# Routing with three early whole-tile marks: eight parts per expert, slots computed in three column batches, pad-row scratch moved

A Trainium2 kernel in raw Bass, reviewed for correctness before it was run.

## The reference

~~~python
import numpy as np
import jax
import jax.numpy as jnp
def _softmax(x, axis=-1):
    return jax.nn.softmax(x, axis=axis)
def _gelu(x):
    return jax.nn.gelu(x, approximate=True)
def _silu(x):
    return jax.nn.silu(x)
def _sigmoid(x):
    return jax.nn.sigmoid(x)
def _layernorm(x, axis=-1, eps=1e-05):
    m = jnp.mean(x, axis=axis, keepdims=True)
    v = jnp.var(x, axis=axis, keepdims=True)
    return (x - m) / jnp.sqrt(v + eps)
def _scatter_add(tgt, idx, src, axis=0):
    return tgt.at[idx].add(src)
def _segment_sum(src, seg, n):
    return jax.ops.segment_sum(src, seg, n)
kernel_name = 'mk_prb_d1_jaxref_r8_3d8673'
def setup_inputs(seed: int=0):
    np.random.seed(seed)
    _w = jnp.asarray
    def _L0_attn_setup():
        import jax, jax.numpy as jnp
        import numpy as np
        from jax import lax
        SPLIT = 8
        DIM = 16
        EPS = 1e-05
        def _branch(q, k, v, cw, cb, H_sp, W_sp, Hg, Wg):
            B, N, C = q.shape
            hd = C
            scale = hd ** (-0.5)
            wsz = H_sp * W_sp
            nh, nw = (Hg // H_sp, Wg // W_sp)
            def part(t):
                t = t.reshape(B, nh, H_sp, nw, W_sp, C).transpose(0, 1, 3, 2, 4, 5)
                return t.reshape(-1, wsz, 1, hd).transpose(0, 2, 1, 3)
            vimg = v.reshape(B, nh, H_sp, nw, W_sp, C).transpose(0, 1, 3, 5, 2, 4)
            vimg = vimg.reshape(-1, C, H_sp, W_sp)
            lepe = lax.conv_general_dilated(vimg, cw, (1, 1), [(1, 1), (1, 1)], dimension_numbers=('NCHW', 'OIHW', 'NCHW'), feature_group_count=C)
            lepe = lepe + cb[None, :, None, None]
            lepe = lepe.reshape(-1, 1, hd, wsz).transpose(0, 1, 3, 2)
            vw = vimg.reshape(-1, 1, hd, wsz).transpose(0, 1, 3, 2)
            attn = jax.nn.softmax(part(q) * scale @ jnp.swapaxes(part(k), -1, -2), axis=-1)
            out = attn @ vw + lepe
            out = out.transpose(0, 2, 1, 3).reshape(B, nh, nw, H_sp, W_sp, C)
            out = out.transpose(0, 1, 3, 2, 4, 5).reshape(B, N, C)
            return out
        key = jax.random.key(seed)
        ks = jax.random.split(key, 8)
        B, H, W = (8, 256, 256)
        d = DIM
        h = d // 2
        return {'x': jax.random.normal(ks[0], (B, H, W), jnp.float32), 'qkv_w': jax.random.normal(ks[1], (d, 3 * d), jnp.float32) * d ** (-0.5), 'conv_w0': jax.random.normal(ks[2], (h, 1, 3, 3), jnp.float32) * 0.3, 'conv_b0': jax.random.normal(ks[3], (h,), jnp.float32) * 0.02, 'conv_w1': jax.random.normal(ks[4], (h, 1, 3, 3), jnp.float32) * 0.3, 'conv_b1': jax.random.normal(ks[5], (h,), jnp.float32) * 0.02, 'proj_w': jax.random.normal(ks[6], (d, d), jnp.float32) * d ** (-0.5), 'proj_b': jax.random.normal(ks[7], (d,), jnp.float32) * 0.02, 'ln_w': jnp.ones((d,), jnp.float32), 'ln_b': jnp.zeros((d,), jnp.float32)}
    _L0_attn_in = _L0_attn_setup()
    def _L0_ffn_setup():
        import jax, jax.numpy as jnp
        import numpy as np
        H = 256
        I = 176
        E = 16
        G = 4
        TOPK_GROUP = 2
        TOP_K = 6
        N_SHARED = 2
        SCALE_FACTOR = 2.5
        B, S = (2, 256)
        def _gate(hs_flat, gate_weight, bias):
            T = hs_flat.shape[0]
            logits = hs_flat @ gate_weight.T
            scores = jax.nn.sigmoid(logits)
            scores_for_choice = scores + bias[None, :]
            gs = scores_for_choice.reshape(T, G, E // G)
            group_scores = jnp.sum(jax.lax.top_k(gs, 2)[0], axis=-1)
            _, group_idx = jax.lax.top_k(group_scores, TOPK_GROUP)
            group_mask = jnp.zeros((T, G), scores.dtype).at[jnp.arange(T)[:, None], group_idx].set(1.0)
            score_mask = jnp.repeat(group_mask, E // G, axis=1)
            tmp_scores = jnp.where(score_mask > 0, scores_for_choice, 0.0)
            _, topk_idx = jax.lax.top_k(tmp_scores, TOP_K)
            topk_weight = jnp.take_along_axis(scores, topk_idx, axis=1)
            topk_weight = topk_weight / (jnp.sum(topk_weight, axis=-1, keepdims=True) + 1e-20)
            topk_weight = topk_weight * SCALE_FACTOR
            return (topk_idx, topk_weight)
        key = jax.random.key(seed)
        ks = jax.random.split(key, 8)
        scale = 0.01
        SI = I * N_SHARED
        return {'hidden_states': jax.random.normal(ks[0], (B, S, H), jnp.float32), 'gate_weight': jax.random.uniform(ks[1], (E, H), jnp.float32, -0.05, 0.05), 'e_score_correction_bias': jnp.zeros((E,), jnp.float32), 'gate_proj': jax.random.normal(ks[2], (E, I, H), jnp.float32) * scale, 'up_proj': jax.random.normal(ks[3], (E, I, H), jnp.float32) * scale, 'down_proj': jax.random.normal(ks[4], (E, H, I), jnp.float32) * scale, 'shared_gate_w': jax.random.normal(ks[5], (SI, H), jnp.float32) * scale, 'shared_up_w': jax.random.normal(ks[6], (SI, H), jnp.float32) * scale, 'shared_down_w': jax.random.normal(ks[7], (H, SI), jnp.float32) * scale}
    _L0_ffn_in = _L0_ffn_setup()
    _d = {'L0_attn_x': _L0_attn_in['x'], 'L0_attn_qkv_w': _L0_attn_in['qkv_w'], 'L0_attn_conv_w0': _L0_attn_in['conv_w0'], 'L0_attn_conv_b0': _L0_attn_in['conv_b0'], 'L0_attn_conv_w1': _L0_attn_in['conv_w1'], 'L0_attn_conv_b1': _L0_attn_in['conv_b1'], 'L0_attn_proj_w': _L0_attn_in['proj_w'], 'L0_attn_proj_b': _L0_attn_in['proj_b'], 'L0_attn_ln_w': _L0_attn_in['ln_w'], 'L0_attn_ln_b': _L0_attn_in['ln_b'], 'L0_ffn_gate_weight': _L0_ffn_in['gate_weight'], 'L0_ffn_e_score_correction_bias': _L0_ffn_in['e_score_correction_bias'], 'L0_ffn_gate_proj': _L0_ffn_in['gate_proj'], 'L0_ffn_up_proj': _L0_ffn_in['up_proj'], 'L0_ffn_down_proj': _L0_ffn_in['down_proj'], 'L0_ffn_shared_gate_w': _L0_ffn_in['shared_gate_w'], 'L0_ffn_shared_up_w': _L0_ffn_in['shared_up_w'], 'L0_ffn_shared_down_w': _L0_ffn_in['shared_down_w']}
    _x0 = _d['L0_attn_x']
    _d['L0_attn_x'] = jax.random.normal(jax.random.fold_in(jax.random.key(seed), 1), (2, 1024, 256), dtype=_x0.dtype)
    del _x0
    return _d
def reference(L0_attn_x, L0_attn_qkv_w, L0_attn_conv_w0, L0_attn_conv_b0, L0_attn_conv_w1, L0_attn_conv_b1, L0_attn_proj_w, L0_attn_proj_b, L0_attn_ln_w, L0_attn_ln_b, L0_ffn_gate_weight, L0_ffn_e_score_correction_bias, L0_ffn_gate_proj, L0_ffn_up_proj, L0_ffn_down_proj, L0_ffn_shared_gate_w, L0_ffn_shared_up_w, L0_ffn_shared_down_w):
    def _L0_attn_ref(x, qkv_w, conv_w0, conv_b0, conv_w1, conv_b1, proj_w, proj_b, ln_w, ln_b):
        import jax, jax.numpy as jnp
        import numpy as np
        from jax import lax
        SPLIT = 8
        DIM = 16
        EPS = 1e-05
        def _branch(q, k, v, cw, cb, H_sp, W_sp, Hg, Wg):
            B, N, C = q.shape
            hd = C
            scale = hd ** (-0.5)
            wsz = H_sp * W_sp
            nh, nw = (Hg // H_sp, Wg // W_sp)
            def part(t):
                t = t.reshape(B, nh, H_sp, nw, W_sp, C).transpose(0, 1, 3, 2, 4, 5)
                return t.reshape(-1, wsz, 1, hd).transpose(0, 2, 1, 3)
            vimg = v.reshape(B, nh, H_sp, nw, W_sp, C).transpose(0, 1, 3, 5, 2, 4)
            vimg = vimg.reshape(-1, C, H_sp, W_sp)
            lepe = lax.conv_general_dilated(vimg, cw, (1, 1), [(1, 1), (1, 1)], dimension_numbers=('NCHW', 'OIHW', 'NCHW'), feature_group_count=C)
            lepe = lepe + cb[None, :, None, None]
            lepe = lepe.reshape(-1, 1, hd, wsz).transpose(0, 1, 3, 2)
            vw = vimg.reshape(-1, 1, hd, wsz).transpose(0, 1, 3, 2)
            attn = jax.nn.softmax(part(q) * scale @ jnp.swapaxes(part(k), -1, -2), axis=-1)
            out = attn @ vw + lepe
            out = out.transpose(0, 2, 1, 3).reshape(B, nh, nw, H_sp, W_sp, C)
            out = out.transpose(0, 1, 3, 2, 4, 5).reshape(B, N, C)
            return out
        B, H, W = x.shape
        Hg, Wg = (H // 4, W // 4)
        C = DIM
        tok = x.reshape(B, H * W // C, C)
        qkv = (tok @ qkv_w).reshape(B, -1, 3, C)
        q, k, v = (qkv[:, :, 0], qkv[:, :, 1], qkv[:, :, 2])
        h = C // 2
        x1 = _branch(q[..., :h], k[..., :h], v[..., :h], conv_w0, conv_b0, 1, SPLIT, Hg, Wg)
        x2 = _branch(q[..., h:], k[..., h:], v[..., h:], conv_w1, conv_b1, SPLIT, 1, Hg, Wg)
        att = jnp.concatenate([x1, x2], axis=-1) @ proj_w + proj_b
        mu = att.mean(-1, keepdims=True)
        var = ((att - mu) ** 2).mean(-1, keepdims=True)
        normed = (att - mu) * lax.rsqrt(var + EPS) * ln_w + ln_b
        tok = tok + normed
        return jnp.transpose(tok, (0, 2, 1)).reshape(B, H, W)
    def _L0_ffn_ref(hidden_states, gate_weight, e_score_correction_bias, gate_proj, up_proj, down_proj, shared_gate_w, shared_up_w, shared_down_w):
        import jax, jax.numpy as jnp
        import numpy as np
        H = 256
        I = 176
        E = 16
        G = 4
        TOPK_GROUP = 2
        TOP_K = 6
        N_SHARED = 2
        SCALE_FACTOR = 2.5
        B, S = (2, 256)
        def _gate(hs_flat, gate_weight, bias):
            T = hs_flat.shape[0]
            logits = hs_flat @ gate_weight.T
            scores = jax.nn.sigmoid(logits)
            scores_for_choice = scores + bias[None, :]
            gs = scores_for_choice.reshape(T, G, E // G)
            group_scores = jnp.sum(jax.lax.top_k(gs, 2)[0], axis=-1)
            _, group_idx = jax.lax.top_k(group_scores, TOPK_GROUP)
            group_mask = jnp.zeros((T, G), scores.dtype).at[jnp.arange(T)[:, None], group_idx].set(1.0)
            score_mask = jnp.repeat(group_mask, E // G, axis=1)
            tmp_scores = jnp.where(score_mask > 0, scores_for_choice, 0.0)
            _, topk_idx = jax.lax.top_k(tmp_scores, TOP_K)
            topk_weight = jnp.take_along_axis(scores, topk_idx, axis=1)
            topk_weight = topk_weight / (jnp.sum(topk_weight, axis=-1, keepdims=True) + 1e-20)
            topk_weight = topk_weight * SCALE_FACTOR
            return (topk_idx, topk_weight)
        b, s, h = hidden_states.shape
        hs = hidden_states.reshape(-1, h)
        T = hs.shape[0]
        topk_idx, topk_weight = _gate(hs, gate_weight, e_score_correction_bias)
        comb = jnp.zeros((T, E), hs.dtype).at[jnp.arange(T)[:, None], topk_idx].add(topk_weight)
        out = jnp.zeros_like(hs)
        for e in range(E):
            g = hs @ gate_proj[e].T
            u = hs @ up_proj[e].T
            inter = jax.nn.silu(g) * u
            out = out + comb[:, e:e + 1] * (inter @ down_proj[e].T)
        y = out.reshape(b, s, h)
        sg = hidden_states @ shared_gate_w.T
        su = hidden_states @ shared_up_w.T
        shared_out = jax.nn.silu(sg) * su @ shared_down_w.T
        return y + shared_out
    x = L0_attn_x
    xn = _layernorm(x, axis=-1)
    x = x + _L0_attn_ref(xn, L0_attn_qkv_w, L0_attn_conv_w0, L0_attn_conv_b0, L0_attn_conv_w1, L0_attn_conv_b1, L0_attn_proj_w, L0_attn_proj_b, L0_attn_ln_w, L0_attn_ln_b) + _L0_ffn_ref(xn, L0_ffn_gate_weight, L0_ffn_e_score_correction_bias, L0_ffn_gate_proj, L0_ffn_up_proj, L0_ffn_down_proj, L0_ffn_shared_gate_w, L0_ffn_shared_up_w, L0_ffn_shared_down_w)
    return x
_drawn_inputs = setup_inputs
def setup_inputs(seed=0):
    import zlib
    import numpy as np
    out = dict(_drawn_inputs(seed))
    spreads = {'L0_attn_ln_w': (1.0, 0.2),
     'L0_attn_ln_b': (0.0, 0.1),
     'L0_ffn_e_score_correction_bias': (0.0, 0.8)}
    factors = {'L0_attn_conv_b1': 3.861,
     'L0_attn_proj_b': 2.912,
     'L0_ffn_gate_weight': 8.0,
     'L0_ffn_gate_proj': 8.0,
     'L0_ffn_up_proj': 8.0,
     'L0_ffn_down_proj': 8.0,
     'L0_ffn_shared_gate_w': 8.0,
     'L0_ffn_shared_up_w': 8.0,
     'L0_ffn_shared_down_w': 8.0,
     'L0_attn_conv_b0': 3.847}
    for name, (base, spread) in spreads.items():
        noise = np.random.default_rng([zlib.crc32(name.encode()), seed]).standard_normal(out[name].shape)
        drawn = base * np.exp(spread * noise) if base else spread * noise
        out[name] = jnp.asarray(drawn.astype(out[name].dtype))
    for name, factor in factors.items():
        out[name] = (out[name] * factor).astype(out[name].dtype)
    return out
~~~

## The kernel before

This version passed the check below.

Parts that the change does not touch are left out, as marked.

~~~python
from contextlib import ExitStack
import concourse.bass as bass
from concourse import mybir
F32 = mybir.dt.float32
F32R = mybir.dt.float32r
I32 = mybir.dt.int32
ALU = mybir.AluOpType
ACT = mybir.ActivationFunctionType
AX = mybir.AxisListType
P = 128
B = 2
ROWS = 1024
H = 256
KT = H // P
T = B * ROWS
C = 16
TOK = H // C
WIN = 8
HD = C // 2
NE = 16
TOP = 6
I = 176
HALF = I // 2
SI = 2 * I
NBLK = 4
BT = T // NBLK
TILES = BT // P
SHARED = -(-SI // P)
UNITS = SHARED * NBLK
UP = 2 * KT * P
WTILE = UP + H
LN_EPS = 1e-5
COMBO = 3 * HD * P
NT = T * TOP // P + NE - 1
RT = NT + 1
KEEP = 8
WHOLE_TILES = 4096 - P
REC = KT * 2 * I + 2 * H
XW = H + NE
RING = 7
LEAD = 4
LANES = 6
FLIGHT_AHEAD, FLIGHT = 2, 3
PAIRS = 22
PACED = 40
YRING = 4
WINDOW_OPS = (41, 41, 41, 41)
AHEAD = 11
SENT_BY = 32
MARKS = (5, 9, 12, 14, 15, 16)
PARTS = 7
READY = {0: MARKS[0] * TOP, MARKS[0] * TOP - NE + 1: MARKS[1] * TOP, MARKS[1] * TOP - NE + 1: TOK * TOP}
DONE = {first: min(mark * TOP + NE - 1, NT) for first, mark in zip((0,) + MARKS[1:], MARKS[1:])}
C_QKV, C_PROJ, C_GATE = 0, 3 * C, 4 * C
C_ROW = C_GATE + KT * NE
R_BIAS, R_LNW, R_LNB, R_PB, R_CW, R_CB = 0, NE, NE + C, NE + 2 * C, NE + 3 * C, NE + 3 * C + 6 * HD
CONSTS = C_ROW + R_CB + 1
WARM_UP, KEEP_WARM = 22, 10
VISITS = C // 2
SHARED_NORMS = range(4, VISITS)
LTS = 4
ROWS_AT = 6
QKV_JOBS = B * WIN * 2
EARLY_JOBS = QKV_JOBS // 2
FIRST_JOBS = 6
JOBS_BEHIND = (0, 2, 3, 4, 5)
LO_POOL = 1
SILS = 3
ROUTE_PLAN = {-1: 23, 0: 1, 1: 1, 2: 8, 3: 1, 4: 12}
HEADS_PLAN = {7: 1, 8: 2, 9: 2, 10: 1, 11: 1}
TAIL = NE - 2
XCHUNKS = ((0, 4), (4, 10), (10, 16))
OUT_CHUNKS = ((0, 4), (4, 8), (8, 12), (12, 15), (15, 16))
ATTX_AT = {40: ((0, 0),), 41: ((0, 1),), 42: ((0, 2),), 43: ((0, 3),), 44: ((1, 0),), 45: ((1, 1),), 46: ((1, 2),), 47: ((1, 3),),
           65: ((2, 0),), 66: ((2, 1),), 67: ((2, 2),), 68: ((2, 3),), 84: ((3, 0), (3, 1)), 85: ((3, 2), (3, 3))}
TRANSPOSES_AT = {50: (0,), 51: (1,), 52: (2,), 53: (3,), 54: (4,), 55: (5,), 56: (6,), 57: (7,),
                 87: (8, 9), 88: (10, 11), 89: (12, 13), 90: (14, 15)}
XN_AT = 87
XN_OUT_AT = 32
FULL = T * TOP // P
PADS_AT = 2
PROJECTIONS_AT = {91 + j: (j,) for j in range(8)}
PROJECTION_WEIGHTS_AT = range(85, 89)
NORM_AT = 100
GROUPS = ((0, 3), (3, 6), (6, 9), (9, 12), (12, 14), (14, 15), (15, 16))
WIDE = 3
FETCHES = tuple((first, last, k) for first, last in GROUPS for k in range(TOP))
FEW, PLACES = 4, 7
ADD_AT = {}
for _n in range(24):
    ADD_AT.setdefault(76 + 14 * _n // 9, []).append(_n)
def place_of(n):
    return n % FEW if n < 2 * FEW else n % PLACES
def before_at(n):
    return next((m for m in range(n - 1, -1, -1) if place_of(m) == place_of(n)), None)
def fetched(n):
    return sum(last - first for first, last, _ in (FETCHES[m] for m in range(n + 1) if place_of(m) == place_of(n)))
def quota_until(t):
    return min(sum(WINDOW_OPS) - AHEAD, 7 * min(t, SENT_BY) // 4 + (19 * max(t - SENT_BY, 0) + 9) // 10)
def attention_quota(t):
    return quota_until(t + 1) - quota_until(t)
# ... lines 102 to 119 left out
def build(nc, x, wall, wexp, consts, out):
    ctx = ExitStack()
    with ctx:
        cursor = [16512]
        def at(name, shape, dt=F32, offset=None):
            size = 4
            for n in shape[1:]:
                size *= n
            if offset is None:
                offset = cursor[0]
                cursor[0] += -(-size // 32) * 32
            return nc.alloc_sbuf_tensor_at(name, shape, dt, offset=offset)
        def sem(name):
            return ctx.enter_context(nc.semaphore(name))
        xn_dram = nc.dram_tensor("xn_dram", [T, H], F32).ap()
        xs_dram = nc.dram_tensor("xs_dram", [(NT + 1) * P, XW], F32).ap()
        y_dram = nc.dram_tensor("y_dram", [NT * P, H], F32).ap()
        yacc = at("yacc", [P, TOK * H])
        prod_at = cursor[0]
        prod = at("prod", [P, 2, HD * P])
        upto_c = at("upto_c", [P, NE, TOK], F32R, prod_at + 1792 * 4)
        sc = at("sc", [P, HD * P])
        cst = at("cst", [P, CONSTS])
        ident = at("ident", [P, P])
# ... lines 144 to 204 left out
        ediag = at("ediag", [P, P], F32R)
        whole = at("whole", [P, (len(MARKS) + 1) * NE], I32)
        assert cursor[0] <= after_w, cursor[0] - after_w
        cursor[0] = after_w
        assert cursor[0] <= 229344, cursor[0]
        guA = [ctx.enter_context(nc.psum_tensor(f"gate{i}", [P, BT], F32)) for i in range(2)]
        guB = [ctx.enter_context(nc.psum_tensor(f"up{i}", [P, BT], F32)) for i in range(2)]
        ps_y = ctx.enter_context(nc.psum_tensor("ps_y", [P, TILES * H], F32))
        misc = [ctx.enter_context(nc.psum_tensor(f"misc{i}", [P, 512], F32)) for i in range(2)]
        x_in = [sem(f"x_in{i}") for i in range(len(XCHUNKS))]
        cst_in, xn_out = sem("cst_in"), sem("xn_out")
        tail_zeros, pads_ok, pad_zeros = sem("tail_zeros"), sem("pads_ok"), sem("pad_zeros")
        xn_in, out_sp, out_act, w_in, tail_in = sem("xn_in"), sem("out_sp"), sem("out_act"), sem("w_in"), sem("tail_in")
        raw_in = [sem(f"raw_in{i}") for i in range(SHARED)]
        sent = [sem(f"sent{i}") for i in range(LANES)]
        xg_in = [sem(f"xg_in{i}") for i in range(RING)]
        put = [sem(f"put{i}") for i in range(YRING)]
        got = [sem(f"got{i}") for i in range(PLACES)]
        added = sem("added")
        masks, zeros, gen, stat = sem("masks"), sem("zeros"), sem("gen"), sem("stat")
        rstd_ok, shift_ok, xn_ok, xn_odd = sem("rstd_ok"), sem("shift_ok"), sem("xn_ok"), sem("xn_odd")
        proj_ok, gw_ok, blk_ok, tp, hi_ok, lo_ok = sem("proj_ok"), sem("gw_ok"), sem("blk_ok"), sem("tp"), sem("hi_ok"), sem("lo_ok")
        lt_ps, lt_sb, both_ok, logit_ps, sig_ok = sem("lt_ps"), sem("lt_sb"), sem("both_ok"), sem("logit_ps"), sem("sig_ok")
        qkv_ps, qkv_ok, qkv_odd = sem("qkv_ps"), sem("qkv_ok"), sem("qkv_odd")
        tables, tri_ok, sel_ok, prefix_ps, ediag_ok, erow_ps, rows_ok = (
            sem("tables"), sem("tri_ok"), sem("sel_ok"), sem("prefix_ps"), sem("ediag_ok"), sem("erow_ps"), sem("rows_ok"))
        slots_ok, weights_ok, norm_ok = sem("slots_ok"), sem("weights_ok"), sem("norm_ok")
        wsplit_hi, wsplit_lo = sem("wsplit_hi"), sem("wsplit_lo")
        g_ps, u_ps, sil_ok, m_ok, ihi_ok, ilo_ok, ilo_dve = (
            sem("g_ps"), sem("u_ps"), sem("sil_ok"), sem("m_ok"), sem("ihi_ok"), sem("ilo_ok"), sem("ilo_dve"))
        d_ok, y_ok = sem("d_ok"), sem("y_ok")
        first_ps, second_ps, xt_sb, gate_ok, mid_ok, it_sb, y_sb = (
            sem("first_ps"), sem("second_ps"), sem("xt_sb"), sem("gate_ok"), sem("mid_ok"), sem("it_sb"), sem("y_sb"))
        step, sub_ok, exp_ok, att_ok, attx_ok = sem("step"), sem("sub_ok"), sem("exp_ok"), sem("att_ok"), sem("attx_ok")
        at_ps, at_sb, z_ps, z_sb, sq_ok = sem("at_ps"), sem("at_sb"), sem("z_ps"), sem("z_sb"), sem("sq_ok")
        var_ok, dev_ok = sem("var_ok"), sem("dev_ok")
        row = cst[:, C_ROW:CONSTS]
        begins = sc[:, 0:5 * (PARTS + 1) * NE].rearrange("p (n e) -> p n e", n=5)
        seg = sc[:, HD * P - TOK * NE:]
        begins_left = sc[:, 5 * (PARTS + 1) * NE:HD * P - TOK * NE]
        xw = xrow[:, :].rearrange("p (c w) -> p c w", w=XW)
        attT = qkv[:, 0:4096].rearrange("p (m h r) -> p m h r", h=2, m=16)
        Z = qkv[:, 4096:8192]
        xn2 = qkv[:, 8192:12288]
        SC, VAL, PAIR, GS, GR, BEAT, EIGHT, SUM, ONE, TWO = 0, 256, 512, 896, 960, 1024, 1280, 1408, 1536, 1792
        MORE, SAME, COUNT = 512, 768, 1024
        prodf = prod[:, :, :].rearrange("p a b -> p (a b)")
        def area(a, n):
            return prodf[:, a:a + n]
        def ce(a):
            return area(a, 256).rearrange("p (c e) -> p c e", e=NE)
        def lane_runs():
            return [(slice(32 * a + b, 32 * a + 32, 2), b, slice(a, 64, 4)) for a in range(4) for b in range(B)]
        def by_lane(table, b, r):
            return table[ROWS * b:ROWS * (b + 1), :].rearrange("(c r) w -> r c w", c=C)[r]
        places = [gat[:, i, :] for i in range(FEW - 1)] + [spare[:, :], sc[:, 0:WIDE * H]] + [prod[:, i, H:H + WIDE * H] for i in range(2)]
        def bank(n):
            return (misc[1][:, :], ps_y[:, 0:2 * H], ps_y[:, 2 * H:4 * H])[n % 3]
        def normed(engine, n):
            both = sum(m in SHARED_NORMS for m in range(n + 1))
            engine.wait_ge(xn_ok, 2 * (n + 1) - both)
            if n in SHARED_NORMS:
                engine.wait_ge(xn_odd, both)
        def lt_bank(n):
            return (guA[0], guA[1], guB[0], guB[1])[n % LTS][0:2 * NE, 0:2 * P]
        def job_bank(n):
            if FIRST_JOBS <= n < EARLY_JOBS:
                return misc[1][:, :]
            if n < FIRST_JOBS:
                return (misc[1][:, :], ps_y[:, 0:2 * H], ps_y[:, 2 * H:4 * H])[n % 3]
            return (misc[1][:, :], misc[0][:, :], ps_y[:, 0:2 * H], ps_y[:, 2 * H:4 * H])[n % 4]
        def qkv_home(bt, i, jh, br):
            c0 = (bt * 2 + br) * COMBO
            home = qkv[:, c0:c0 + COMBO].rearrange("p (t d k) -> p t d k", t=3, d=HD)
            if br == 0:
                return home[:, :, :, i * 16 + jh * 8:i * 16 + jh * 8 + 8]
# ... lines 281 to 283 left out
        def landed(engine, lanes, n):
            for i, lane in enumerate(lanes):
                if len(range(i, n, LANES)):
                    engine.wait_ge(lane, 16 * len(range(i, n, LANES)))
        def zero_tiles(engine, t0, t1, done):
            engine.dma_start(xs_dram[t0 * P:t1 * P, :].rearrange("(t p) w -> p t w", p=P),
                             zrow[:, :].unsqueeze(1).to_broadcast([P, t1 - t0, XW])).then_inc(done, 16)
        def zero_pads(engine, queue, quads):
# ... lines 292 to 294 left out
            for e in quads:
                queue.load(regs, pad_row[0:1, e:e + 4])
                for reg in regs:
                    row0 = queue.snap(reg, min_val=0, max_val=NT * P)
                    engine.dma_start(xs_dram[bass.ds(row0, P), :], zrow[:, :]).then_inc(pad_zeros, 16)
        def zeros_left(engine):
            engine.wait_ge(tail_zeros, 16)
            engine.wait_ge(pad_zeros, 16 * NE)
        def load_x(engine, n, b_of):
            c0, c1 = XCHUNKS[n]
            for run, b, r in lane_runs():
                if b == b_of:
                    engine.dma_start(yacc[run, c0 * H:c1 * H].rearrange("p (c w) -> p c w", w=H),
                                     x[b].rearrange("(c r) w -> r c w", c=C)[r, c0:c1, :]).then_inc(x_in[n], 16)
        def store_out(engine, i, b, done):
            c0, c1 = OUT_CHUNKS[i]
            engine.wait_ge(norm_ok, (c1 - 1) // TILES + 1)
            engine.wait_ge(added, TOP * sum(first < c1 for first, _ in GROUPS))
            for run, b_of, r in lane_runs():
                if b_of == b:
                    engine.dma_start(out[b].rearrange("(c r) w -> r c w", c=C)[r, c0:c1, :],
                                     yacc[run, c0 * H:c1 * H].rearrange("p (c w) -> p c w", w=H)).then_inc(done, 16)
        block = ctx.enter_context(nc.Block())
        @block.sync
        def _(sp):
            for n in range(len(XCHUNKS)):
                load_x(sp, n, 0)
                if n == 1:
# ... lines 323 to 325 left out
            sp.wait_ge(zeros, 1)
            zero_tiles(sp, FULL, NT + 1, tail_zeros)
            for e in range(TAIL):
                sp.dma_start(wrec[:, e * REC:(e + 1) * REC], wexp[:, e * REC:(e + 1) * REC]).then_inc(w_in, 16)
# ... lines 330 to 337 left out
            def load_tile(t):
                if t in READY:
                    landed(sp, sent, READY[t])
                if t >= RING:
                    sp.wait_ge(mid_ok, t - RING + 1)
# ... lines 343 to 346 left out
            for t in range(LEAD):
                load_tile(t)
            for t in range(NT + 3):
                if t + LEAD < NT:
                    load_tile(t + LEAD)
                if t >= 3:
# ... lines 353 to 362 left out
            for i in range(len(OUT_CHUNKS)):
                store_out(sp, i, 0, out_sp)
            sp.wait_ge(out_sp, 16 * 4 * len(OUT_CHUNKS))
            for i in range(YRING):
                sp.wait_ge(put[i], 16 * len(range(i, NT, YRING)))
        @block.gpsimd
        def _(pool):
# ... lines 370 to 381 left out
            def power(q):
                c0, c1 = XCHUNKS[q]
                pool.wait_ge(stat, q + 1)
                nc.gpsimd.tensor_tensor(rstd[:, c0:c1], mv[:, c0:c1, 1], expo[:, 0:c1 - c0], ALU.pow).then_inc(rstd_ok, 1)
                pool.wait_ge(rstd_ok, q + 1)
                nc.gpsimd.tensor_tensor(mv[:, c0:c1, 0], mv[:, c0:c1, 0], rstd[:, c0:c1], ALU.mult).then_inc(shift_ok, 1)
            def split_lo(m):
                pool.wait_ge(wsplit_hi, m + 1)
# ... lines 390 to 430 left out
            def stored(c):
                for i in range(YRING):
                    pool.wait_ge(put[i], 16 * len(range(i, DONE[c], YRING)))
            for n, (first, last, k) in enumerate(FETCHES):
                if k == 0 and first in DONE:
# ... lines 436 to 446 left out
        def _(act):
# ... lines 448 to 450 left out
            def norm(n):
                act.wait_ge(shift_ok, [q for q in range(len(XCHUNKS)) if XCHUNKS[q][0] <= 2 * n][-1] + 1)
                for c in (2 * n,) if n in SHARED_NORMS else (2 * n, 2 * n + 1):
                    nc.scalar.activation(xw[:, c, 0:H], yacc[:, c * H:(c + 1) * H], ACT.Identity, bias=mv[:, c, 0:1],
# ... lines 455 to 471 left out
            def exponentials(b):
                act.wait_ge(sub_ok, b + 1)
                nc.scalar.activation(sc[:, :], sc[:, :], ACT.Exp, scale=HD ** -0.5).then_inc(exp_ok, 1)
            def silu(u):
                act.wait_ge(g_ps, u + 1)
# ... lines 477 to 503 left out
            act.wait_ge(logit_ps, VISITS)
            nc.scalar.activation(area(SC, 256), misc[0][:, 0:TOK * NE], ACT.Sigmoid).then_inc(sig_ok, 1)
            for u in range(UNITS):
                first, second, last = late_jobs(u - 2)
# ... lines 508 to 594 left out
            for i in range(len(OUT_CHUNKS)):
                store_out(act, i, 1, out_act)
            act.wait_ge(out_act, 16 * 4 * len(OUT_CHUNKS))
        @block.tensor
        def _(pe):
# ... lines 600 to 669 left out
            def gate_up(u, between):
# ... lines 671 to 673 left out
                else:
                    pe.wait_ge(lt_sb, VISITS)
                pe.wait_ge(lo_ok, VISITS if b else 2)
                pe.wait_ge(wsplit_lo, tile + 1)
                for a, (ps, done) in enumerate(((guA[u % 2], g_ps), (guB[u % 2], u_ps))):
# ... lines 679 to 816 left out
        def _(dve):
# ... lines 818 to 821 left out
            def settle(but=0):
                dve.wait_ge(step, mine.value() - but)
            def tt(o, a, b, op, but=0):
                settle(but)
                do(nc.vector.tensor_tensor(o, a, b, op))
            def norms(q):
# ... lines 828 to 835 left out
                do(nc.vector.tensor_scalar(mv[:, c0:c1, 0], mv[:, c0:c1, 0], -1.0, None, ALU.mult))
                nc.vector.tensor_scalar_add(mv[:, c0:c1, 1], mv[:, c0:c1, 1], LN_EPS).then_inc(stat, 1)
            def low(n):
                dve.wait_ge(hi_ok, n + 1)
# ... lines 840 to 844 left out
            def norm(n):
                dve.wait_ge(shift_ok, [q for q in range(len(XCHUNKS)) if XCHUNKS[q][0] <= 2 * n][-1] + 1)
                c = 2 * n + 1
                nc.vector.tensor_scalar(xw[:, c, 0:H], yacc[:, c * H:(c + 1) * H], rstd[:, c:c + 1], mv[:, c, 0:1], ALU.mult, ALU.add
# ... lines 849 to 868 left out
            def projection_weights():
# ... lines 870 to 877 left out
                yield
                tt(pblk[:, :].rearrange("p (j c) -> p j c", c=C),
                   cst[:, C_PROJ:C_PROJ + C].unsqueeze(1).to_broadcast([P, WIN, C]),
                   mask8[:, :].unsqueeze(2).to_broadcast([P, WIN, C]), ALU.mult)
# ... lines 882 to 884 left out
                do(nc.vector.tensor_copy(prow[:, 0:C], row[0:2, R_PB:R_PB + C]))
                tt(lo_row, row[0:2, R_PB:R_PB + C], prow[:, 0:C].bitcast(F32), ALU.subtract)
                yield
                do(nc.vector.tensor_scalar(hi_row, prow[:, 0:C].bitcast(F32), ident[0:2, 0:1], None, ALU.mult))
                settle()
                do(nc.vector.tensor_scalar(lo_row, lo_row, ident[0:2, 1:2], None, ALU.mult))
                settle()
                nc.vector.tensor_tensor(prow[:, :].rearrange("p (j c) -> p j c", c=C), hi_row.unsqueeze(1).to_broadcast([2, WIN, C]),
# ... lines 893 to 898 left out
            def ranks(values, n, dst):
                beats = area(BEAT, TOK * n * n).rearrange("p (c e f) -> p c e f", c=TOK, e=n)
                for e in range(n):
                    mine_e = values[:, :, e:e + 1]
                    if e:
                        do(nc.vector.tensor_tensor(beats[:, :, e, 0:e], values[:, :, 0:e],
                                                   mine_e.to_broadcast([P, TOK, e]), ALU.is_ge))
                    else:
                        settle()
                    do(nc.vector.tensor_tensor(beats[:, :, e, e:n], values[:, :, e:n],
# ... lines 909 to 913 left out
            def eights(values):
                settle()
                for c in range(TOK):
                    do(nc.vector.max(area(EIGHT + c * KEEP, KEEP), values[:, c, :]))
                    if c % 4 == 3:
                        yield
            def routing():
                dve.wait_ge(tri_ok, 1)
                dve.wait_ge(sig_ok, 1)
                do(nc.vector.tensor_tensor(ce(VAL), ce(SC), row[:, R_BIAS:R_BIAS + NE].unsqueeze(1).to_broadcast([P, TOK, NE]),
                                           ALU.add))
                yield
                v = area(VAL, 256).rearrange("p (n f) -> p n f", f=4)
                pr = area(PAIR, 384).rearrange("p (n s) -> p n s", s=6)
                settle()
                for to, left, right in ((slice(0, 2), slice(0, 2), slice(2, 4)), (slice(2, 4), slice(0, 4, 2), slice(1, 4, 2)),
# ... lines 930 to 932 left out
                settle()
                do(nc.vector.tensor_reduce(area(GS, 64), pr, AX.X, ALU.max))
                yield
                gr = area(GR, 64)
                for _ in ranks(area(GS, 64).rearrange("p (c g) -> p c g", g=4), 4, gr.rearrange("p (c g) -> p c g", g=4)):
                    yield
                settle()
                do(nc.vector.tensor_scalar(gr, gr, 2.0, None, ALU.is_lt))
                yield
                tt(v, v, gr.unsqueeze(2).to_broadcast([P, 64, 4]), ALU.mult)
                yield
                for _ in eights(ce(VAL)):
                    yield
                sixth = area(EIGHT, KEEP * TOK).rearrange("p (c k) -> p c k", k=KEEP)[:, :, TOP - 1:TOP].to_broadcast([P, TOK, NE])
                settle()
                do(nc.vector.tensor_tensor(ce(MORE), ce(VAL), sixth, ALU.is_gt))
                do(nc.vector.tensor_tensor(ce(SAME), ce(VAL), sixth, ALU.is_equal))
                yield
                settle()
                do(nc.vector.tensor_reduce(area(SUM, TOK), ce(MORE), AX.X, ALU.add))
                do(nc.vector.tensor_tensor_scan(area(COUNT, 256), seg[:, :], area(SAME, 256), 0.0, ALU.mult, ALU.add))
                yield
                tt(ce(COUNT), ce(COUNT), area(SUM, TOK).unsqueeze(2).to_broadcast([P, TOK, NE]), ALU.add)
                settle()
                do(nc.vector.scalar_tensor_tensor(area(SAME, 256), area(COUNT, 256), TOP + 0.5, area(SAME, 256), ALU.is_lt, ALU.mult))
                yield
                settle()
                nc.vector.tensor_tensor(selm[:, 0:TOK * NE], area(MORE, 256), area(SAME, 256), ALU.add).then_inc(sel_ok, 1)
                yield
                chosen = selm[:, 0:TOK * NE].bitcast(F32)
                total, comb = area(SUM, TOK), ce(ONE)
                dve.wait_ge(sel_ok, 1)
                by_expert = area(COUNT, 256)
                do(nc.vector.tensor_tensor(by_expert.rearrange("p (e c) -> p c e", c=TOK), ce(MORE), ce(SAME), ALU.add))
                settle()
                nc.vector.tensor_tensor_scan(upto_c[:, :, :].rearrange("p e c -> p (e c)"), seg[:, :], by_expert, 0.0, ALU.mult, ALU.add
                                             ).then_inc(sel_ok, 1)
                yield
                do(nc.vector.tensor_tensor(comb, chosen.rearrange("p (c e) -> p c e", e=NE), ce(SC), ALU.mult))
                settle()
                do(nc.vector.tensor_reduce(total, comb, AX.X, ALU.add))
                settle()
                do(nc.vector.tensor_scalar_add(total, total, 1e-20))
                settle()
                do(nc.vector.reciprocal(total, total))
                settle()
                nc.vector.scalar_tensor_tensor(xw[:, :, H:XW], comb, 2.5, total.unsqueeze(2).to_broadcast([P, TOK, NE]), ALU.mult,
                                               ALU.mult).then_inc(weights_ok, 1)
                yield
                counts = misc[0][:, TOK * NE:(TOK + len(MARKS)) * NE]
                upto, tiles, begin, shift, work = (begins[:, i, :] for i in range(5))
                every_part = slice(NE, (PARTS + 1) * NE)
                dve.wait_ge(prefix_ps, 1)
                do(nc.vector.tensor_copy(whole[:, 0:2 * NE], counts[:, 0:2 * NE]))
                do(nc.vector.tensor_scalar(whole[:, 2 * NE:], counts[:, NE:], P - 1.0, None, ALU.add))
                settle()
                do(nc.vector.tensor_scalar(whole[:, :], whole[:, :], WHOLE_TILES, None, ALU.bitwise_and))
                settle()
                do(nc.vector.tensor_copy(upto[:, every_part], whole[:, :]))
                yield
                later, sooner = slice(2 * NE, (PARTS + 1) * NE), slice(NE, PARTS * NE)
                tt(tiles[:, every_part], upto[:, every_part], upto[:, 0:PARTS * NE], ALU.subtract)
                settle()
                do(nc.vector.tensor_tensor_scan(work[:, every_part], all1[:, 0:PARTS * NE].bitcast(F32), tiles[:, every_part], 0.0,
                                                ALU.mult, ALU.add))
                tt(begin[:, every_part], work[:, every_part], tiles[:, every_part], ALU.subtract)
                settle()
                do(nc.vector.scalar_tensor_tensor(shift[:, every_part], begin[:, every_part], 1.0, upto[:, 0:PARTS * NE],
                                                  ALU.add, ALU.subtract))
                tt(work[:, later], shift[:, later], shift[:, sooner], ALU.subtract)
                inner, end, base = (begins_left[0:1, a:b] for a, b in ((0, (PARTS - 1) * NE), ((PARTS - 1) * NE, PARTS * NE),
                                                                      (PARTS * NE, (PARTS + 1) * NE)))
                do(nc.vector.tensor_tensor(inner.rearrange("p (n e) -> p n e", e=NE),
                                           upto[0:1, sooner].rearrange("p (n e) -> p n e", e=NE),
                                           upto[0:1, PARTS * NE:].unsqueeze(1).to_broadcast([1, PARTS - 1, NE]), ALU.is_lt))
                do(nc.vector.tensor_scalar(base, upto[0:1, PARTS * NE:], float(P), None, ALU.max))
                tt(inner, inner, work[0:1, later], ALU.mult)
                settle()
                do(nc.vector.tensor_reduce(end, inner.rearrange("p (n e) -> p e n", e=NE), AX.X, ALU.add))
                settle()
                do(nc.vector.scalar_tensor_tensor(end, end, -1.0 - P, shift[0:1, NE:2 * NE], ALU.add, ALU.add))
                settle()
                nc.vector.tensor_tensor(pad_row[:, :], end, base, ALU.add).then_inc(pads_ok, 1)
                yield
                dve.wait_ge(weights_ok, 1)
                def slots_of(c0, c1):
                    wide, n_e = c1 - c0, PARTS - 1
                    runs = area(0, n_e * wide * NE).rearrange("p (n c e) -> p n c e", n=n_e, c=wide)
                    slot = ce(TWO)[:, c0:c1, :]
                    pos = misc[0][:, c0 * NE:c1 * NE].rearrange("p (c e) -> p c e", e=NE)
                    def parts_of(ap):
                        return ap.rearrange("p (n e) -> p n e", e=NE).unsqueeze(2).to_broadcast([P, n_e, wide, NE])
                    settle()
                    do(nc.vector.tensor_tensor(runs, pos.unsqueeze(1).to_broadcast([P, n_e, wide, NE]), parts_of(upto[:, sooner]),
                                               ALU.is_ge))
                    do(nc.vector.tensor_tensor(slot, pos, shift[:, NE:2 * NE].unsqueeze(1).to_broadcast([P, wide, NE]), ALU.add))
                    yield
                    settle(1)
                    do(nc.vector.tensor_tensor(runs, runs, parts_of(work[:, later]), ALU.mult))
                    yield
                    settle()
                    do(nc.vector.tensor_tensor(runs[:, 0:3], runs[:, 0:3], runs[:, 3:6], ALU.add))
                    yield
                    settle()
                    do(nc.vector.tensor_tensor(slot, slot, runs[:, 0], ALU.add))
                    do(nc.vector.tensor_tensor(runs[:, 1], runs[:, 1], runs[:, 2], ALU.add))
                    tt(slot, slot, runs[:, 1], ALU.add)
                    tt(slot, slot, chosen[:, c0 * NE:c1 * NE].rearrange("p (c e) -> p c e", e=NE), ALU.mult)
                    yield
                    settle()
                    for c in range(c0, c1):
                        do(nc.vector.max(area(EIGHT + c * KEEP, KEEP), ce(TWO)[:, c, :]))
                        if c % 4 == 3:
                            some = slice((c - 3) * KEEP, (c + 1) * KEEP)
                            settle()
                            nc.vector.tensor_scalar(slot_i[:, some], area(EIGHT + some.start, 4 * KEEP), -1.0, None, ALU.add
                                                    ).then_inc(slots_ok, 1)
                            yield
                for c0, c1 in ((0, 4), (4, TOK)):
                    for _ in slots_of(c0, c1):
                        yield
                one = work[:, 0:1]
                do(nc.vector.tensor_scalar(tiles[:, every_part], begin[:, every_part], lane_f[:, 0:1], None, ALU.is_le))
                settle()
                do(nc.vector.tensor_reduce(one, tiles[:, every_part], AX.X, ALU.add))
                settle()
                do(nc.vector.tensor_scalar(whole[:, 0:1], one, -1.0, None, ALU.add))
                settle()
                do(nc.vector.tensor_scalar(whole[:, 1:2], whole[:, 0:1], NE - 1, None, ALU.bitwise_and))
                settle()
                do(nc.vector.tensor_copy(one, whole[:, 1:2]))
                settle()
                nc.vector.tensor_scalar(ediag[:, :], ident[:, :], one, None, ALU.mult).then_inc(ediag_ok, 1)
                yield
            def tile_experts():
                dve.wait_ge(weights_ok, 1)
                dve.wait_ge(erow_ps, 1)
                nc.vector.tensor_scalar(w_row[:, :], misc[0][0:1, 384:384 + RT], float(REC), None, ALU.mult).then_inc(rows_ok, 1)
                nc.vector.tensor_scalar(e_row[:, :], misc[0][0:1, 384:384 + RT], float(H), None, ALU.add).then_inc(rows_ok, 1)
            def mult(u):
                dve.wait_ge(u_ps, u + 1)
                dve.wait_ge(sil_ok, u + 1)
                nc.vector.tensor_tensor(sil[:, u % SILS, :], guB[u % 2][:, :], sil[:, u % SILS, :], ALU.mult).then_inc(m_ok, 1)
            def lo(u):
                dve.wait_ge(ihi_ok, u + 1)
                nc.vector.tensor_tensor(in_lo[:, u % SILS, :], sil[:, u % SILS, :], in_hi[:, u % 2, :].bitcast(F32), ALU.subtract
                                        ).then_inc(ilo_dve, 1)
            def y_sum(b):
                dve.wait_ge(d_ok, SHARED * (b + 1))
# ... lines 1082 to 1109 left out
            def keys(ap, d):
                return ap.rearrange("p (d w k) -> p d k w", d=HD, k=WIN)[:, d]
            def attention():
                kwq = "p (k w q) -> p k w q"
                for b in range(2 * B):
                    if b < 2:
                        dve.wait_ge(qkv_ok, EARLY_JOBS)
                    else:
                        dve.wait_ge(qkv_ok, QKV_JOBS - EARLY_JOBS // 4)
                        dve.wait_ge(qkv_odd, EARLY_JOBS // 4)
                    q, k, vv = (qkv[:, b * COMBO + n * 1024:b * COMBO + (n + 1) * 1024] for n in range(3))
                    s = sc[:, :]
                    def score(d, but):
                        to = s if d == 0 else prod[:, d % 2, :]
                        qd = q.rearrange("p (d w q) -> p d w q", d=HD, q=WIN)[:, d]
                        tt(to.rearrange(kwq, k=WIN, q=WIN), qd.unsqueeze(1).to_broadcast([P, WIN, 16, WIN]),
                           keys(k, d).unsqueeze(3).to_broadcast([P, WIN, 16, WIN]), ALU.mult, but)
                    score(0, 0)
                    yield
                    for d in range(1, HD, 2):
                        score(d, 0 if d == 1 else 1)
                        yield
                        if d + 1 < HD:
                            score(d + 1, 1)
                            yield
                        tt(s, s, prod[:, d % 2, :], ALU.add, 1 if d + 1 < HD else 0)
                        yield
                        if d + 1 < HD:
                            tt(s, s, prod[:, (d + 1) % 2, :], ALU.add)
                            yield
                    sk = s.rearrange("p (k t) -> p k t", k=WIN)
# ... lines 1141 to 1148 left out
                    br = b % 2
                    taps = row[:, R_CW:R_CW + 6 * HD].rearrange("p (r t d) -> p r t d", r=2, t=3)[:, br]
                    v3, q3, p3 = (a.rearrange("p (d w t) -> p d w t", d=HD, t=WIN) for a in (vv, q, prod[:, 0, :]))
                    v2, q2, p2 = (a.rearrange("p d w t -> p d (w t)") for a in (v3, q3, p3))
                    tt(q2, v2, taps[:, 1].unsqueeze(2).to_broadcast([P, HD, P]), ALU.mult)
                    yield
                    for t, (o, i) in ((0, (slice(1, 8), slice(0, 7))), (2, (slice(0, 7), slice(1, 8)))):
                        tt(p2, v2, taps[:, t].unsqueeze(2).to_broadcast([P, HD, P]), ALU.mult)
                        yield
                        tt(q3[:, :, :, o], q3[:, :, :, o], p3[:, :, :, i], ALU.add)
# ... lines 1159 to 1248 left out
            def add_results(n):
# ... lines 1250 to 1254 left out
                if parts.value():
                    dve.wait_ge(norm_ok, parts.value())
                nc.vector.tensor_tensor(acc, acc, places[place_of(n)][:, 0:(last - first) * H], ALU.add).then_inc(added, 1)
                sums.add()
            route = routing()
# ... lines 1260 to 1315 left out
EXP_AT = {next(t for t in range(1, NT) if quota_until(t - 1) >= sum(WINDOW_OPS[:b]) + 17 - AHEAD): b for b in range(2 * B)}
def kernel(**inputs):
# ... lines 1318 to 1339 left out
    bias = np.tile(np.concatenate([a["L0_attn_conv_b0"], a["L0_attn_conv_b1"]]), WIN)[:, None]
    gate = a["L0_ffn_gate_weight"].T.reshape(KT, P, NE).transpose(1, 0, 2).reshape(P, KT * NE)
    consts = np.ascontiguousarray(np.concatenate(
        [np.tile(a["L0_attn_qkv_w"], (WIN, 1)), np.tile(a["L0_attn_proj_w"], (WIN, 1)), gate,
# ... lines 1344 to 1346 left out
    args = [nc.dram_tensor(k, v.shape, mybir.dt.from_np(v.dtype), kind="ExternalInput").ap() for k, v in arrays.items()]
    o = nc.dram_tensor("out", (B, ROWS, H), F32, kind="ExternalOutput").ap()
# ... lines 1349 to 1352 left out
~~~

## The change

The change lets the first expert tiles load after 4 of 16 token columns instead of 5, with further release points at columns 6 and 9. It does this by using three rounded-down marks (`FLOORS = 3`) and eight parts per expert. `READY`, `DONE`, the count rounding and the seven-term slot sum are generalised to match. Slots are computed in batches of 4, 4 and 8 columns, so the second scatter batch also starts sooner. The wider `begins` table leaves too little of `sc`, so the pad-row temporaries move to the retired `VAL` area.

~~~diff
--- before.py
+++ after.py
@@ -46,12 +46,16 @@
 YRING = 4
 WINDOW_OPS = (41, 41, 41, 41)
 AHEAD = 11
 SENT_BY = 32
-MARKS = (5, 9, 12, 14, 15, 16)
-PARTS = 7
-READY = {0: MARKS[0] * TOP, MARKS[0] * TOP - NE + 1: MARKS[1] * TOP, MARKS[1] * TOP - NE + 1: TOK * TOP}
-DONE = {first: min(mark * TOP + NE - 1, NT) for first, mark in zip((0,) + MARKS[1:], MARKS[1:])}
+MARKS = (4, 6, 9, 12, 14, 15, 16)
+FLOORS = 3
+PARTS = len(MARKS) + 1
+READY = {0: MARKS[0] * TOP}
+for _n, _mark in enumerate(MARKS[:FLOORS]):
+    READY[_mark * TOP - NE + 1] = (MARKS[_n + 1] if _n + 1 < FLOORS else TOK) * TOP
+ENDS = MARKS[FLOORS - 1:]
+DONE = {first: min(mark * TOP + NE - 1, NT) for first, mark in zip((0,) + ENDS, ENDS)}
 C_QKV, C_PROJ, C_GATE = 0, 3 * C, 4 * C
 C_ROW = C_GATE + KT * NE
 R_BIAS, R_LNW, R_LNB, R_PB, R_CW, R_CB = 0, NE, NE + C, NE + 2 * C, NE + 3 * C, NE + 3 * C + 6 * HD
 CONSTS = C_ROW + R_CB + 1
@@ -65,9 +69,9 @@
 FIRST_JOBS = 6
 JOBS_BEHIND = (0, 2, 3, 4, 5)
 LO_POOL = 1
 SILS = 3
-ROUTE_PLAN = {-1: 23, 0: 1, 1: 1, 2: 8, 3: 1, 4: 12}
+ROUTE_PLAN = {-1: 23, 0: 1, 1: 1, 2: 8, 3: 4, 4: 12}
 HEADS_PLAN = {7: 1, 8: 2, 9: 2, 10: 1, 11: 1}
 TAIL = NE - 2
 XCHUNKS = ((0, 4), (4, 10), (10, 16))
 OUT_CHUNKS = ((0, 4), (4, 8), (8, 12), (12, 15), (15, 16))
@@ -240,9 +244,8 @@
         var_ok, dev_ok = sem("var_ok"), sem("dev_ok")
         row = cst[:, C_ROW:CONSTS]
         begins = sc[:, 0:5 * (PARTS + 1) * NE].rearrange("p (n e) -> p n e", n=5)
         seg = sc[:, HD * P - TOK * NE:]
-        begins_left = sc[:, 5 * (PARTS + 1) * NE:HD * P - TOK * NE]
         xw = xrow[:, :].rearrange("p (c w) -> p c w", w=XW)
         attT = qkv[:, 0:4096].rearrange("p (m h r) -> p m h r", h=2, m=16)
         Z = qkv[:, 4096:8192]
         xn2 = qkv[:, 8192:12288]
@@ -982,10 +985,10 @@
                 counts = misc[0][:, TOK * NE:(TOK + len(MARKS)) * NE]
                 upto, tiles, begin, shift, work = (begins[:, i, :] for i in range(5))
                 every_part = slice(NE, (PARTS + 1) * NE)
                 dve.wait_ge(prefix_ps, 1)
-                do(nc.vector.tensor_copy(whole[:, 0:2 * NE], counts[:, 0:2 * NE]))
-                do(nc.vector.tensor_scalar(whole[:, 2 * NE:], counts[:, NE:], P - 1.0, None, ALU.add))
+                do(nc.vector.tensor_copy(whole[:, 0:FLOORS * NE], counts[:, 0:FLOORS * NE]))
+                do(nc.vector.tensor_scalar(whole[:, FLOORS * NE:], counts[:, (FLOORS - 1) * NE:], P - 1.0, None, ALU.add))
                 settle()
                 do(nc.vector.tensor_scalar(whole[:, :], whole[:, :], WHOLE_TILES, None, ALU.bitwise_and))
                 settle()
                 do(nc.vector.tensor_copy(upto[:, every_part], whole[:, :]))
@@ -999,10 +1002,10 @@
                 settle()
                 do(nc.vector.scalar_tensor_tensor(shift[:, every_part], begin[:, every_part], 1.0, upto[:, 0:PARTS * NE],
                                                   ALU.add, ALU.subtract))
                 tt(work[:, later], shift[:, later], shift[:, sooner], ALU.subtract)
-                inner, end, base = (begins_left[0:1, a:b] for a, b in ((0, (PARTS - 1) * NE), ((PARTS - 1) * NE, PARTS * NE),
-                                                                      (PARTS * NE, (PARTS + 1) * NE)))
+                inner, end, base = (area(VAL, (PARTS + 1) * NE)[0:1, a:b] for a, b in (
+                    (0, (PARTS - 1) * NE), ((PARTS - 1) * NE, PARTS * NE), (PARTS * NE, (PARTS + 1) * NE)))
                 do(nc.vector.tensor_tensor(inner.rearrange("p (n e) -> p n e", e=NE),
                                            upto[0:1, sooner].rearrange("p (n e) -> p n e", e=NE),
                                            upto[0:1, PARTS * NE:].unsqueeze(1).to_broadcast([1, PARTS - 1, NE]), ALU.is_lt))
                 do(nc.vector.tensor_scalar(base, upto[0:1, PARTS * NE:], float(P), None, ALU.max))
@@ -1033,11 +1036,12 @@
                     settle()
                     do(nc.vector.tensor_tensor(runs[:, 0:3], runs[:, 0:3], runs[:, 3:6], ALU.add))
                     yield
                     settle()
-                    do(nc.vector.tensor_tensor(slot, slot, runs[:, 0], ALU.add))
-                    do(nc.vector.tensor_tensor(runs[:, 1], runs[:, 1], runs[:, 2], ALU.add))
-                    tt(slot, slot, runs[:, 1], ALU.add)
+                    do(nc.vector.tensor_tensor(slot, slot, runs[:, 6], ALU.add))
+                    do(nc.vector.tensor_tensor(runs[:, 0], runs[:, 0], runs[:, 1], ALU.add))
+                    tt(slot, slot, runs[:, 2], ALU.add, 1)
+                    tt(slot, slot, runs[:, 0], ALU.add)
                     tt(slot, slot, chosen[:, c0 * NE:c1 * NE].rearrange("p (c e) -> p c e", e=NE), ALU.mult)
                     yield
                     settle()
                     for c in range(c0, c1):
@@ -1047,9 +1051,9 @@
                             settle()
                             nc.vector.tensor_scalar(slot_i[:, some], area(EIGHT + some.start, 4 * KEEP), -1.0, None, ALU.add
                                                     ).then_inc(slots_ok, 1)
                             yield
-                for c0, c1 in ((0, 4), (4, TOK)):
+                for c0, c1 in ((0, 4), (4, 8), (8, TOK)):
                     for _ in slots_of(c0, c1):
                         yield
                 one = work[:, 0:1]
                 do(nc.vector.tensor_scalar(tiles[:, every_part], begin[:, every_part], lane_f[:, 0:1], None, ALU.is_le))
~~~

## The check

The check is the build for the chip, then a run in the instruction-level simulator with its race detector on. The run must end, and the outputs must be finite and agree with the reference within bounds. The ways it can end:

A. it passes
B. a data race: two accesses to the same memory (SBUF, PSUM or DRAM) that nothing orders, a PSUM bank conflict among them
C. a semaphore race: a wait that different increments can meet, or an increment or clear that is not ordered with a wait and can change what the wait sees
D. deadlock or hang: instructions wait on each other for ever, whether the build finds the cycle, the simulator stops, or the run times out
E. NaN or inf turns up in an output or on the way
F. wrong values: finite, but they differ from the reference by more than the check allows
G. a read of memory that was never written or still holds another tile's data, or an access out of bounds
H. the build refuses the kernel: no space, an operand or instruction that the hardware rules do not allow, or a check of the builder such as low-precision accumulation
I. the chip stops the program with an error

## The review, before the run

**Part arithmetic, safe.** `whole` holds floors of marks 4, 6, 9 and ceilings of 9, 12, 14, 15, 16, which is 8·16 entries. `counts[:, (FLOORS - 1) * NE:]` supplies 5·16 values for `whole[:, 3*NE:]`. Every part boundary is a multiple of 128 and non-decreasing. The last ceiling still bounds the total at 96+15 = 111 tiles.

**READY and DONE, safe.** Rounded-down tiles through mark m number at least 6m−15. That gives `READY` = {0: 24, 9: 36, 21: 54, 39: 96}. Tiles below 9, 21 and 39 contain only rows from columns below 4, 6 and 9. `ENDS` is (9, 12, 14, 15, 16), so `DONE` is unchanged. Its keys still match group starts.

**Slot sum, safe.** With seven terms, `runs[:, 0:3] += runs[:, 3:6]`, then terms 6, 2 and 0+1 are added, so each counts once. `tt(slot, slot, runs[:, 2], ALU.add, 1)` leaves only `runs0 += runs1` in flight, which touches neither operand. The next `tt` settles fully.

**Space.**
- `begins` is 5·9·16 = 720, below `seg` at 768.
- `runs` is 448, 448 and 896 words, below `EIGHT` at 1280.
- PSUM counts end at 256+112 = 368, before the expert row at 384.
- `all1[:, 0:128]` fits if the tensor is [P, P]; its declaration is not shown.
- `whole` grows by 64 bytes under an assert whose slack is not shown.

**Semaphore counts, safe as far as shown.** `slots_ok` still rises four times and `pads_ok` once. The slot batches add only local `step` waits. Routing now takes four more yields (5+5+6 against 5+7). `ROUTE_PLAN` grows by three, and its last entry of 12 appears to have slack.

**Least trusted: `inner`, `end`, `base` in `area(VAL, 144)`.** They occupy `prod` words 256–367, 368–383 and 384–399 on partition 0. The last reader is `nc.vector.tensor_tensor(pad_row[:, :], end, base, ALU.add).then_inc(pads_ok, 1)`. It raises `pads_ok`, not `step`, so `mine` does not count it.

What follows is `yield`, `dve.wait_ge(weights_ok, 1)` and then `slots_of(0, 4)`. There `settle()` asks only for steps already complete before the pad-row instruction. `weights_ok` belongs to an earlier instruction.

Next comes `do(nc.vector.tensor_tensor(runs, ...))` with `runs = area(0, 7*4*16)`, words 0–447. It overwrites all of `end` and `base`. No shown DVE wait proves the pad-row read finished.

Before the change these operands lay in `begins_left`, in `sc`, which the slot code does not touch. The hazard is therefore new.

The VectorE page of the Trainium skill says the gap between vector instructions is no data-visibility fence and that a same-engine read-after-write needs a semaphore. It does not settle write-after-read. The kernel's own style does treat that case as needing a wait. `score(d, 0 if d == 1 else 1)` settles to exactly the depth that retires the earlier reader of `prod[:, d % 2]`.

Two things could still save it:
- the detector may accept same-engine program order for a write after a read;
- shared-expert work run at the `yield` may include a wait that implies a later DVE instruction completed. The loop that spends `ROUTE_PLAN` is not shown.

A wait on `pads_ok` before `slots_of`, or a home beyond word 448, would remove the doubt. Values would most likely still be right under in-order execution, so the symptom would be a race report.

**Numerics.** Counts and slots are small exact integers in fp32, and the largest rounding input is 2048+127, below 4096. No new rounding enters.

Chances: A 39%, B 47%, C 2%, D 2%, E 1%, F 3%, G 2%, H 4%, I 0%.

Forecast: B

## The result

The version failed with a data race.

~~~text
RaceCondition: Single-core race (core 0)
WRITE(prod_50) without proper synchronization with prior op READ(prod_50) which is DVE instruction #122, but this WRITE is only synchronized with DVE instructions through #121.
Prior Instruction I-8400 : DVE TensorTensor wait:S[step]>=97 out=[dt.int32@pad_row_66_set:[[16, 1], [1, 16]]] in=[dt.float32@prod_50_set+368:[[2048, 1], [1, 16]], dt.float32@prod_50_set+384:[[2048, 1], [1, 16]]] op=AluOpType.add  update:S[pads_ok]++1
Current Instruction I-8408 : DVE TensorTensor wait:S[step]>=97 out=[dt.float32@prod_50_set:[[2048, 128], [1, 448]]] in=[dt.float32@misc0_set:[[512, 128], [0, 7], [1, 64]], dt.float32@sc_52_set+16:[[1024, 128], [16, 7], [0, 4], [1, 16]]] op=AluOpType.is_ge  update:S[step]++1
~~~

## The repair

A later version passed the same check. Against the failing version:

~~~diff
--- before.py
+++ after.py
@@ -979,51 +979,51 @@
                 settle()
                 do(nc.vector.reciprocal(total, total))
                 settle()
                 nc.vector.scalar_tensor_tensor(xw[:, :, H:XW], comb, 2.5, total.unsqueeze(2).to_broadcast([P, TOK, NE]), ALU.mult,
                                                ALU.mult).then_inc(weights_ok, 1)
                 yield
                 counts = misc[0][:, TOK * NE:(TOK + len(MARKS)) * NE]
                 upto, tiles, begin, shift, work = (begins[:, i, :] for i in range(5))
                 every_part = slice(NE, (PARTS + 1) * NE)
+                dve.wait_ge(weights_ok, 1)
                 dve.wait_ge(prefix_ps, 1)
                 do(nc.vector.tensor_copy(whole[:, 0:FLOORS * NE], counts[:, 0:FLOORS * NE]))
                 do(nc.vector.tensor_scalar(whole[:, FLOORS * NE:], counts[:, (FLOORS - 1) * NE:], P - 1.0, None, ALU.add))
                 settle()
                 do(nc.vector.tensor_scalar(whole[:, :], whole[:, :], WHOLE_TILES, None, ALU.bitwise_and))
                 settle()
                 do(nc.vector.tensor_copy(upto[:, every_part], whole[:, :]))
                 yield
                 later, sooner = slice(2 * NE, (PARTS + 1) * NE), slice(NE, PARTS * NE)
                 tt(tiles[:, every_part], upto[:, every_part], upto[:, 0:PARTS * NE], ALU.subtract)
                 settle()
                 do(nc.vector.tensor_tensor_scan(work[:, every_part], all1[:, 0:PARTS * NE].bitcast(F32), tiles[:, every_part], 0.0,
                                                 ALU.mult, ALU.add))
                 tt(begin[:, every_part], work[:, every_part], tiles[:, every_part], ALU.subtract)
                 settle()
                 do(nc.vector.scalar_tensor_tensor(shift[:, every_part], begin[:, every_part], 1.0, upto[:, 0:PARTS * NE],
                                                   ALU.add, ALU.subtract))
                 tt(work[:, later], shift[:, later], shift[:, sooner], ALU.subtract)
-                inner, end, base = (area(VAL, (PARTS + 1) * NE)[0:1, a:b] for a, b in (
+                inner, end, base = (area(ONE, (PARTS + 1) * NE)[0:1, a:b] for a, b in (
                     (0, (PARTS - 1) * NE), ((PARTS - 1) * NE, PARTS * NE), (PARTS * NE, (PARTS + 1) * NE)))
                 do(nc.vector.tensor_tensor(inner.rearrange("p (n e) -> p n e", e=NE),
                                            upto[0:1, sooner].rearrange("p (n e) -> p n e", e=NE),
                                            upto[0:1, PARTS * NE:].unsqueeze(1).to_broadcast([1, PARTS - 1, NE]), ALU.is_lt))
                 do(nc.vector.tensor_scalar(base, upto[0:1, PARTS * NE:], float(P), None, ALU.max))
                 tt(inner, inner, work[0:1, later], ALU.mult)
                 settle()
                 do(nc.vector.tensor_reduce(end, inner.rearrange("p (n e) -> p e n", e=NE), AX.X, ALU.add))
                 settle()
                 do(nc.vector.scalar_tensor_tensor(end, end, -1.0 - P, shift[0:1, NE:2 * NE], ALU.add, ALU.add))
                 settle()
                 nc.vector.tensor_tensor(pad_row[:, :], end, base, ALU.add).then_inc(pads_ok, 1)
                 yield
-                dve.wait_ge(weights_ok, 1)
                 def slots_of(c0, c1):
                     wide, n_e = c1 - c0, PARTS - 1
                     runs = area(0, n_e * wide * NE).rearrange("p (n c e) -> p n c e", n=n_e, c=wide)
                     slot = ce(TWO)[:, c0:c1, :]
                     pos = misc[0][:, c0 * NE:c1 * NE].rearrange("p (c e) -> p c e", e=NE)
                     def parts_of(ap):
                         return ap.rearrange("p (n e) -> p n e", e=NE).unsqueeze(2).to_broadcast([P, n_e, wide, NE])
                     settle()
                     do(nc.vector.tensor_tensor(runs, pos.unsqueeze(1).to_broadcast([P, n_e, wide, NE]), parts_of(upto[:, sooner]),
~~~

## Which parts matter

Each of these was run through the same check:

- only the part of the repair at lines 988 to 988 (from `dve.wait_ge(prefix_ps, 1)`) of the failing version: failed with a data race, as before
- only the part of the repair at lines 1006 to 1006 (from `inner, end, base = (area(VAL, (PARTS + 1) * NE)[0:1, a:b] for a, b in `) of the failing version: passed the check
- only the part of the repair at lines 1020 to 1020 (from `dve.wait_ge(weights_ok, 1)`) of the failing version: failed with a data race, as before

## Why

**The fault.** The wider `begins` now fills words 0–719 of `sc`, and `seg` starts at 768. Only 48 words remain there, while the pad-row scratch needs (8+1)·16 = 144. The change therefore moves `inner`, `end` and `base` to `area(VAL, (PARTS + 1) * NE)`, which lies in `prod`. With VAL = 256 and PARTS = 8, `inner` is words 256–367, `end` is 368–383 and `base` is 384–399, all on partition 0.

Their last reader is `nc.vector.tensor_tensor(pad_row[:, :], end, base, ALU.add).then_inc(pads_ok, 1)`. The tool lists it as I-8400, DVE instruction #122, with inputs at `prod_50_set+368` and `+384`. It raises `pads_ok`. It does not raise `step`, the semaphore that `settle()` waits on.

After the `yield` and the wait on `weights_ok`, `slots_of(0, 4)` calls `settle()` and writes `runs = area(0, n_e * wide * NE)`. That is 7·4·16 = 448 words from word 0, the `[1, 448]` output of I-8408. The input at `misc0_set` with no offset identifies it as the first batch. Words 368–399 of partition 0 are both read by I-8400 and written by I-8408.

Both instructions wait for `S[step]>=97`, so nothing between them moved `step`. That wait proves DVE instructions through #121 finished and says nothing of #122. `weights_ok` belongs to an earlier instruction, so waiting on it does not help. The detector does not accept program order on VectorE as ordering this write after this read.

Before the change the three operands were in `begins_left`, in `sc`. The slot code does not write there, so the same missing count did no harm.

**The repair.** Line 1006 replaces VAL by ONE, and run alone it passed. The scratch becomes words 1536–1679. The slot code writes `runs` at 0–447, or 0–895 in the eight-column batch, `EIGHT` at 1280–1407 and `TWO` at 1792–2047. None of these touches the new home. The overlap is gone, so this is a cure and does not merely quiet the check. The slot code does not write the new words at all, and its later `settle()` calls wait on counted DVE instructions issued after the pad-row read.

Line 988, which adds an earlier `dve.wait_ge(weights_ok, 1)`, failed alone with a data race, as before. So did line 1020, which drops the old one. Together they move one wait. The move has a plausible purpose: `comb` is `ce(ONE)`, and the last instruction that reads it raises only `weights_ok`, so the new scratch overwrites something with the same kind of uncounted reader.

Yet line 1006 alone passed with the wait still in its old place. Between the `comb` read and the first write of `inner` there are several settles on `step` increments of later DVE instructions. The tool's wording, "through #121", suggests that such a wait covers every earlier DVE instruction too.

A `dve.wait_ge(pads_ok, 1)` before `slots_of` would name the reader directly; not run.

**Not settled.** Whether the moved wait guards against anything that the settles do not already cover is not shown. Whether the failing version's values were right is not shown either, since the run stopped at the race.

## On a chip

Harm looks very unlikely, though no run above measures it. The pad-row add reads 16 elements per input, while the later write reaches word 368 only after 368 elements of its own, and the VectorE page of the Trainium skill gives fp32 `tensor_tensor` one element per cycle; the PSUM page of the Trainium skill calls the VectorE queue strict FIFO. The VectorE page warns of stale same-engine reads after writes but does not settle a write after a read, so the rest is inference from the code.

## The review in hindsight

The review chose B and named the place. The deciding step was reading which semaphore the last reader raises: "It raises `pads_ok`, not `step`, so `mine` does not count it." It then set words 368–399 against the 448 words of `runs` and noted that the old home in `sc` was never touched by the slot code. The tool's message repeats these offsets.

One of the two doubts it kept, that work run at the `yield` might contain a covering wait, rested on lines left out. The message closes it: the write is "only synchronized with DVE instructions through #121".

One suggestion was too loose: "or a home beyond word 448, would remove the doubt". The first batch's write of `slot` in `ce(TWO)`, words 1792–1855, follows the `runs` write with no `settle()` between. A home there would have had the same missing order (not run). Words 1536–1679, which the repair uses, avoid both writes.

## What to carry to other kernels

When scratch moves into a shared area, find the last reader of the scratch and the first later writer of those words, and check that the writer's wait covers that very reader. An instruction that raises a special semaphore instead of the engine's running counter is not proved finished by a wait on the counter that counts only instructions before it. Being on the same engine did not satisfy the race detector for a write after a read. A missing count can lie harmless for as long as nobody reuses the buffer, so moving a buffer calls for checking its readers again.
